# A change to a kernel

A Trainium2 kernel in raw Bass. Each change is traced through the code before it is run; then its result is given, and at the end why.

## The inputs

The reference program's inputs, by name, type and shape:

~~~text
L0_attn_hidden_states: float32 [8, 256, 512]
L0_attn_w_in: float32 [1284, 512]
L0_attn_conv_w: float32 [768, 4]
L0_attn_conv_b: float32 [768]
L0_attn_A_log: float32 [4]
L0_attn_D: float32 [4]
L0_attn_dt_bias: float32 [4]
L0_attn_w_out: float32 [512, 512]
L0_attn_ln1_w: float32 [512]
L0_attn_ln2_w: float32 [512]
L0_attn_gate_w: float32 [1792, 512]
L0_attn_up_w: float32 [1792, 512]
L0_attn_down_w: float32 [512, 1792]
L0_ffn_W_up: float32 [512, 512]
L0_ffn_gate_w: float32 [4, 512]
L0_ffn_expert_bias: float32 [4]
L0_ffn_lora_A: float32 [4, 8, 512]
L0_ffn_lora_B: float32 [4, 512, 8]
~~~

## The kernel

This version passes the check below. Parts that the changes do not touch are left out, as marked.

~~~python
from contextlib import ExitStack
import concourse.bass as bass
from concourse import mybir
F32 = mybir.dt.float32
F16 = mybir.dt.float16
BF16 = mybir.dt.bfloat16
I32 = mybir.dt.int32
ALU = mybir.AluOpType
ACT = mybir.ActivationFunctionType
AX = mybir.AxisListType
P = 128
D = 512
KB = D // P
SEQ = 256
TILES = SEQ // P
GROUPS = 8
H = 4
TAPS = 4
FBLK = 14
XBC = 6
E = 4
# ... lines 22 to 28 stand in the diff
S_MIX = S_DOWN + AHEAD
S_LATE = S_MIX + 3 * (FBLK - EARLY)
S_LIN = 52
UNITS = S_LIN + KB
SLOTS = UNITS + SHIFT
def s_gate(f):
    return S_GU + 2 * f if f < EARLY else S_MIX + 3 * (f - EARLY)
def s_up(f):
    return s_gate(f) + 1
def s_down(f):
    if f < AHEAD:
        return S_DOWN + f
    return S_MIX + 3 * (f - AHEAD) + 2 if f < AHEAD + FBLK - EARLY else S_LATE + f - AHEAD - FBLK + EARLY
ROOT_D = 22.63
ACT_SCALE = 64.0
TOP = 30000.0
BF_SLACK = 1.02
SERIES = 1.0 / 64
TINY = 1e-36
TINY_SQ = 1e-24
EXP_TOP = 204
POW2 = 0x7F800000
class Chain:
    def __init__(self, eng, sem, per, wait=None):
        self.eng, self.sem, self.per, self.wait = eng, sem, per, wait or eng.wait_ge
# ... lines 54 to 62 left out
def build(nc, x, w_in, w_dt, w_out, w_gate, w_up, w_down, w_lin, w_gl, lora_b, cols, rows, ln_rows, out):
# ... lines 64 to 66 left out
    with ctx:
        def sb(name, shape, dt=F32):
            return ctx.enter_context(nc.sbuf_tensor(name, shape, dt))
        def ps(name):
            return ctx.enter_context(nc.psum_tensor(name, [P, 512], F32))
        made = {}
        def sem(name):
            if name not in made:
                made[name] = ctx.enter_context(nc.semaphore(name))
            return made[name]
        W = sb("weights", [P, SLOTS, 512])
        wo = sb("w_out_t", [P, KB, 512])
        Wh = W[:].bitcast(F16).rearrange("p u (s n) -> p u s n", s=2)
        dt_raw = sb("dt_raw", [P, KB, H])[:]
        dt_w = sb("dt_w", [P, 2, KB, H], F16)
        gl_w = sb("gl_w", [P, 2, KB, E + E * R], F16)
        lora_1 = sb("lora_b_1", [4 * E * R, D], BF16)
        lora_2 = sb("lora_b_2", [2 * E * R, D], BF16)
        colt = sb("cols_t", [P, 30])
        conv_w, conv_b = colt[:, 0:24], colt[:, 24:30]
        lnt = sb("ln_rows_t", [P, 2, D])
        rowt = sb("rows_t", [P, 16])
        neg_a = sb("neg_a", [P, H])
        cw = sb("conv_ws", [P, XBC * TAPS])
        ident = sb("ident", [P, P])
        tri = sb("tri", [P, P])
        below = sb("below", [P, P])
        ones = sb("ones", [P, P])
# ... lines 95 to 101 stand in the diff
        h01 = sb("h01", [P, TILES, D])
        hn = sb("hn", [P, TILES, D])
        ht = sb("ht", [P, 2, KB, SEQ], F16)
        pad = sb("conv_pad", [P, XBC, TAPS - 1 + SEQ])
        xbc = sb("xbc", [P, XBC, SEQ])
        sz = sb("silu_z", [P, H, SEQ])
        tok = sb("tok", [P, 3, P])
        stats_a = sb("stats_a", [P, TILES, 6])
        mv_a = sb("mv_a", [P, TILES, 2])
        s_a = sb("small_a", [P, 2, TILES])
        dts = sb("dts", [P, 6, TILES, H])
        a_t = sb("a_t", [P, TILES, H])
        ra = sb("ra", [P, TILES, H, P])
        dec = sb("dec", [P, TILES, H, P])
        w0 = sb("w0", [P, H])
        tdt = hn[:].rearrange("p t (h q) -> p t h q", h=H)
        xw = hn[:, 0].rearrange("p (h q) -> p h q", h=H)
        ce = hn[:, 1].rearrange("p (h q) -> p h q", h=H)
        y = sb("y", [P, H, SEQ])
        ss = sb("sumsq", [P, 2, TILES])
        h2t = sb("h2t", [P, 2, KB, SEQ], F16)
        h1b = sb("h1b", [P, TILES, D])
        sg = sb("sg", [P, 2, SEQ])
# ... lines 125 to 130 left out
        h3t = sb("h3t", [P, 2, KB, SEQ], F16)
        gl_raw = h3t[:, 1].rearrange("p k q -> p (k q)").bitcast(F32)[:, 0:KB * (E + E * R)]\
            .rearrange("p (k n) -> p k n", k=KB)
        lora_raw, lora_rest = h3[:, 0], h3[:, 1]
        square = h3t[:, 0].rearrange("p k q -> p (k q)").bitcast(F32)
        stats_c = sb("stats_c", [P, TILES, 6])
        mv_c = sb("mv_c", [P, TILES, 2])
        s_c = sb("small_c", [P, TILES])
        lg = sb("logits", [P, TILES, E])
        zs = sb("zs", [P, TILES, E * R])
        zr = sb("zr", [P, TILES, E * R])
        zp = sb("z_parts", [P, TILES, 6, E * R], BF16)
        mx = sb("mx", [P, TILES])
        eq = sb("eq", [P, TILES, E])
        seen = sb("seen", [P, TILES, E])
        hot = sb("hot", [P, TILES, E])
        zt_1 = sb("zt_1", [4 * E * R, SEQ], BF16)
        zt_2 = sb("zt_2", [2 * E * R, SEQ], BF16)
        def upper(t):
            return t.bitcast(BF16).rearrange("p (n two) -> p n two", two=2)[:, :, 1]
        GU = [ps("gu0"), ps("gu1")]
        ACC = [ps("acc0"), ps("acc1")]
        WA = [ps("wa0"), ps("wa1"), ps("wa2")]
        WC = ps("wc")
        T_IN, T_GATE, T_UP, T_DOWN, T_LIN = range(5)
# ... lines 156 to 163 stand in the diff
        ln_scale = bound[:, 4:6]
        FS = [(0, EARLY), (EARLY, 7), (7, 11), (11, FBLK)]
        PIECES = [(T_IN, a, a + 2) for a in range(0, 10, 2)]
        PIECES += [(t, a, b) for a, b in FS for t in (T_GATE, T_UP)]
        PIECES += [(T_DOWN, a, b) for a, b in ((0, AHEAD), (AHEAD, 5), (5, 9), (9, 12), (12, FBLK))]
        PIECES += [(T_LIN, 0, KB)]
        SOURCE = {T_IN: w_in, T_GATE: w_gate, T_UP: w_up, T_DOWN: w_down, T_LIN: w_lin}
        SLOT = {T_IN: lambda u: u, T_GATE: s_gate, T_UP: s_up, T_DOWN: s_down, T_LIN: lambda k: S_LIN + k}
        def pieces_of(t):
            return [n for n, p in enumerate(PIECES) if p[0] == t]
        def raw_of(n):
# ... lines 175 to 198 stand in the diff
            return GU[b] if head(g) else WA[b]
        def dt_bank(g):
            return WC if head(g) else WA[2]
        def xw_of(g):
            return first_xw if head(g) else xw
        def ce_of(g):
            return first_ce if head(g) else ce
        def alone(g):
            return isinstance(g, int) and g == GROUPS - 1
        def h3t_bank(g, b):
            return GU[0] if alone(g) and b == 1 else WC
        def u_bank(g, j):
            return ACC[j] if alone(g) else WC
        split, small_split = sem("split"), sem("small_split")
        s_piece = [sem(f"piece{n}_loaded") for n in range(len(PIECES))]
        wo_loaded = sem("wo_loaded")
        small_loaded, lora_loaded = sem("small_loaded"), sem("lora_loaded")
        x_loaded, xc_loaded, stored = sem("x_loaded"), sem("xc_loaded"), sem("stored")
        masks_made = sem("masks_made")
        def prev(g, per, k, eng, s):
            if not (isinstance(g, int) and g == 0):
                eng.wait_ge(s, g * per - per + k)
        block = ctx.enter_context(nc.Block())
# ... lines 222 to 229 left out
        def _(sp):
            def load_piece(n):
                t, a, b = PIECES[n]
# ... lines 233 to 236 left out
            sp.dma_start(lnt[:].rearrange("p t d -> p (t d)"), ln_rows.broadcast_to([P, 2 * D]))\
                .then_inc(small_loaded, 16)
            sp.dma_start(colt[:], cols).then_inc(small_loaded, 16)
            sp.dma_start(rowt[:], rows.broadcast_to([P, 16])).then_inc(small_loaded, 16)
            sp.dma_start(dt_raw, w_dt).then_inc(small_loaded, 16)
            for n in range(pieces_of(T_DOWN)[0]):
                load_piece(n)
            sp.dma_start(wo[:], w_out.rearrange("k p n -> p k n")).then_inc(wo_loaded, 16)
            sp.dma_start(gl_raw, w_gl).then_inc(lora_loaded, 16)
            sp.dma_start(lora_raw, lora_b).then_inc(lora_loaded, 16)
            for n in range(pieces_of(T_DOWN)[0], len(PIECES)):
                load_piece(n)
            def step(a, b, c):
                if a is not None and not (isinstance(a, int) and a == 0):
                    sp.wait_ge(sem("h0_ready"), a * 2)
                    sp.dma_start(xa[:], x_g[a]).then_inc(x_loaded, 16)
                if c is not None:
                    prev(c, 32, 32, sp, stored)
                    if isinstance(c, int) and c == 0:
# ... lines 256 to 263 left out
        def _(pool):
            nc.gpsimd.memset(ident[:], 0.0).then_inc(masks_made, 1)
# ... lines 266 to 272 left out
            nc.gpsimd.affine_select(out=ident[:], in_=ident[:], compare_op=ALU.not_equal, fill=1.0, base=0,
# ... lines 274 to 291 left out
            def a_scan_in(g):
                pool.wait_ge(sem("a_ready"), g + 1)
                for j in range(TILES):
                    if j == 0:
                        prev(g, 3, 3, pool, sem("dec_ps_ready"))
                    nc.gpsimd.tensor_tensor(ra[:, j], tri[:].unsqueeze(1).broadcast_to([P, H, P]),
                                            a_t[:, j].unsqueeze(2).broadcast_to([P, H, P]), ALU.mult)\
                        .then_inc(sem("ra_ready"), 1)
            def a_tdt(g):
                for j in range(TILES):
                    nc.gpsimd.tensor_tensor(tdt[:, j], tri[:].unsqueeze(1).broadcast_to([P, H, P]),
                                            dts[:, 4, j].unsqueeze(2).broadcast_to([P, H, P]), ALU.mult)\
# ... lines 304 to 310 left out
            def a_xw(g):
# ... lines 312 to 314 left out
                nc.gpsimd.tensor_tensor(xw_of(g), tok[:, 0].unsqueeze(1).broadcast_to([P, H, P]),
                                        w0[:].unsqueeze(2).broadcast_to([P, H, P]), ALU.mult)\
# ... lines 317 to 326 left out
            def b_copy(g):
                if not (isinstance(g, int) and g == 0):
# ... lines 329 to 331 left out
            def norm_c(g, n, scale):
                wait_apart(sem("stats_c_ready"), g * 3 + n)
                inv_std(chain_c, s_c[:], mv_c[:, :, 1], 1.0 / scale ** 2, EPS / scale ** 2,
# ... lines 335 to 376 left out
        def _(eng):
# ... lines 378 to 381 left out
            def small_hi(t):
                raw, w = (dt_raw, dt_w) if t == T_IN else (gl_raw, gl_w)
                eng.wait_ge(sem("small_scaled"), 1 + (t == T_LIN))
                nc.scalar.activation(w[:, 0], raw, ACT.Copy).then_inc(sem("small_hi"), 1)
            def upper_halves(units):
                for u in units:
                    t = matrix_of[u]
                    if u >= SHIFT:
                        wait_split(eng, [u - SHIFT])
                    eng.wait_ge(sem("scale_ready"), chain_of[t] + 1)
                    nc.scalar.activation(Wh[:, u, 0], W[:, u + SHIFT], ACT.Copy, scale=sv[:, t:t + 1])\
                        .then_inc(sem("hi_done"), 1)
            def prepare(f):
                for t, units in later.get(f, []):
                    upper_halves(units)
                if f == 12:
                    small_hi(T_LIN)
# ... lines 399 to 405 left out
            def a_conv(g, b):
# ... lines 407 to 413 left out
                for m in range(2):
                    c = 2 * b + m
                    nc.scalar.activation(xbc[:, c], src[:, m * SEQ:(m + 1) * SEQ], ACT.Identity,
                                         bias=conv_b[:, c:c + 1],
                                         scale=cw[:, c * TAPS + TAPS - 1:c * TAPS + TAPS])\
# ... lines 419 to 426 left out
            def a_z(g, b):
                eng.wait_ge(sem("z_ps_ready"), g * 2 + b + 1)
                prev(g, 2, 2, eng, sem("y_ready"))
                nc.scalar.activation(sz[:, 2 * b:2 * b + 2], z_bank(g, b)[:].rearrange("p (m s) -> p m s", m=2),
                                     ACT.Silu, scale=inv_in).then_inc(sem("sz_ready"), 1)
            def a_dt(g):
                eng.wait_ge(sem("dtv_ready"), g + 1)
                chain_a(nc.scalar.activation(dts[:, 1], dts[:, 0], ACT.Abs))
                chain_a(nc.scalar.activation(dts[:, 2], dts[:, 1], ACT.Exp, scale=-1.0))
# ... lines 436 to 454 left out
            def a_sumsq(g, j):
# ... lines 456 to 458 left out
                nc.scalar.activation(hn[:, j], h01[:, j], ACT.Square, accum_out=ss[:, 0, j:j + 1])\
                    .then_inc(sem("sumsq_ready"), 1)
            def a_t2(g):
                for b in range(2):
                    eng.wait_ge(sem("h2t_ps_ready"), g * 2 + b + 1)
                    prev(g, FBLK, FBLK, eng, sem("gu_ready"))
                    nc.scalar.activation(h2t[:, 0, 2 * b:2 * b + 2].rearrange("p k s -> p (k s)"),
                                         WA[1 + b][:], ACT.Copy).then_inc(sem("h2t_hi"), 1)
            def b_silu(g, f):
                eng.wait_ge(sem("gu_ready"), g * FBLK + f + 1)
                if f >= 2:
                    eng.wait_ge(sem("act_ready"), g * FBLK + f - 1)
                else:
                    prev(g, FBLK, FBLK - 1 + f, eng, sem("act_ready"))
                nc.scalar.activation(sg[:, f % 2], GU[f % 2][:, 0:SEQ], ACT.Silu, scale=inv_gate)\
                    .then_inc(sem("sg_ready"), 1)
            def b_hi(g, f):
                eng.wait_ge(sem("prod_ready"), g * FBLK + f + 1)
                if f >= 4:
                    eng.wait_ge(sem("down_done"), g * FBLK + f - 3)
                else:
                    prev(g, FBLK, last_in_slot(f) + 1, eng, sem("down_done"))
# ... lines 481 to 487 left out
            def c_zt(g):
                eng.wait_ge(sem("zt_ps_ready"), g + 1)
                prev(g, 2, 2, eng, sem("u_ps_ready"))
                bank = WC[:].bitcast(BF16)
                nc.scalar.activation(zt_1[:], bank[:, 0:SEQ], ACT.Copy).then_inc(sem("zt_ready"), 1)
                nc.scalar.activation(zt_2[:], bank[0:2 * E * R, SEQ:2 * SEQ], ACT.Copy).then_inc(sem("zt_ready"), 1)
            def c_u(g, j):
                eng.wait_ge(sem("u_ps_ready"), g * 2 + j + 1)
                nc.scalar.activation(h3[:, j], u_bank(g, j)[:], ACT.Copy, scale=inv_lin).then_inc(sem("u_ready"), 1)
# ... lines 497 to 504 left out
            def step(a, b, c):
                if a is not None:
                    chain_a.group(a)
                for f in range(FBLK):
                    if isinstance(a, int) and a == 1:
# ... lines 510 to 513 left out
                    if a is not None and f in A_AT:
                        A_AT[f](a)
                    if c is not None and f in C_AT:
                        C_AT[f](c)
                if a is not None:
                    chain_a.close()
            def first():
                chain_a.group(0)
                prep_a()
                a_t1(0)
                small_hi(T_IN)
                upper_halves(range(0, 9))
                a_conv(0, 0)
                upper_halves([9])
                a_dt(0)
                a_silu(0, 0)
                a_conv(0, 1)
                a_conv(0, 2)
                a_tok(0)
                a_exp(0, 0)
                a_exp(0, 1)
                a_exp(0, 2)
                a_silu(0, 1)
# ... lines 537 to 548 stand in the diff
        @block.vector
        def _(dve):
            setup = Chain(dve, sem("dve_setup"), 0)
            setup.group(0)
            def wait_apart(s, value):
                dve.wait_ge(s, value)
                dve.sem_inc(sem("dve_waited"), 1)
            chain_a = Chain(dve, sem("dve_a"), 20, wait_apart)
            chain_c = Chain(dve, sem("dve_c"), 19, wait_apart)
            def ln_row(n):
                if True:
                    m, r = bound[:, 6 + n:7 + n], bound[:, 8 + n:9 + n]
                    setup(nc.vector.tensor_reduce(m, lnt[:, n], AX.X, ALU.max, apply_absolute_value=True))
                    setup(nc.vector.tensor_scalar(m, m, TINY, ROOT_D / TOP, ALU.max, ALU.mult))
                    setup(nc.vector.reciprocal(r, m))
                    setup(nc.vector.tensor_single_scalar(ln_scale[:, n:n + 1].bitcast(I32), r.bitcast(I32), POW2,
                                                         ALU.bitwise_and))
# ... lines 566 to 591 stand in the diff
            def prep_scale(c):
                t0, t1 = CHAINS[c]
                m, s = big[:, t0:t1], sv[:, t0:t1]
                dve.wait_ge(sem("spread_ready"), c + 1)
                setup(nc.vector.tensor_reduce(m, WC[:, 0:(t1 - t0) * P].rearrange("p (t n) -> p t n", n=P),
                                              AX.X, ALU.max))
                setup(nc.vector.tensor_scalar(m, m, TINY_SQ, BF_SLACK, ALU.max, ALU.mult))
                setup(nc.vector.tensor_single_scalar(m.bitcast(I32), m.bitcast(I32), 24, ALU.logical_shift_right))
                setup(nc.vector.tensor_scalar(m.bitcast(I32), m.bitcast(I32), -1, EXP_TOP, ALU.mult, ALU.add))
                nc.vector.tensor_single_scalar(s.bitcast(I32), m.bitcast(I32), 23, ALU.logical_shift_left)\
                    .then_inc(sem("scale_ready"), 1)
                dve.wait_ge(sem("scale_ready"), c + 1)
            def prep_inverse(c):
                t0, t1 = CHAINS[c]
                s, r = sv[:, t0:t1], iv[:, t0:t1]
                setup(nc.vector.reciprocal(r, s))
                if c == 0:
                    setup(nc.vector.tensor_scalar(r, r, inv_ln[0], None, ALU.mult))
                    setup(nc.vector.tensor_scalar(cw[:], conv_w, inv_in, None, ALU.mult))
                    dve.wait_ge(sem("exp_a_log"), 1)
                    setup(nc.vector.tensor_scalar(neg_a[:], neg_a[:], -1.0, None, ALU.mult))
                if c == 1:
                    setup(nc.vector.tensor_scalar(r, r, inv_ln[1], None, ALU.mult))
                    setup(nc.vector.tensor_scalar(act_scale, inv_gate, inv_up, 2.0 ** 45, ALU.mult, ALU.mult))
                    setup(nc.vector.reciprocal(act_scale, act_scale))
                    setup(nc.vector.tensor_scalar(up_to_act, act_scale, inv_up, None, ALU.mult))
                if c == 2:
                    setup(nc.vector.tensor_scalar(inv_lin, inv_lin, 1.0 / ACT_SCALE, None, ALU.mult))
                    setup(nc.vector.reciprocal(inv_down, act_scale))
                    setup(nc.vector.tensor_scalar(inv_down, inv_down, inv_down_w, None, ALU.mult))
            def prep_small(t, part):
                raw, w, n = (dt_raw, dt_w, 0) if t == T_IN else (gl_raw, gl_w, 1)
                if part == 0:
                    nc.vector.tensor_scalar(raw, raw, sv[:, t:t + 1], None, ALU.mult)\
                        .then_inc(sem("small_scaled"), 1)
                else:
                    dve.wait_ge(sem("small_hi"), 1 + n)
                    nc.vector.tensor_tensor(w[:, 1], raw, w[:, 0], ALU.subtract).then_inc(small_split, 1)
            def prep_lora():
                n = E * R
                setup(nc.vector.tensor_copy(lora_1[:], lora_raw))
                setup(nc.vector.tensor_tensor(lora_rest, lora_raw, lora_1[:], ALU.subtract))
                setup(nc.vector.tensor_copy(lora_2[0:n], lora_rest[0:n]))
                setup(nc.vector.tensor_tensor(lora_2[0:n], lora_rest[0:n], lora_2[0:n], ALU.subtract))
                setup(nc.vector.tensor_copy(lora_2[n:2 * n], lora_raw[n:2 * n]))
# ... lines 637 to 639 left out
            def lower_halves(units):
                for u in units:
                    t = matrix_of[u]
                    dve.wait_ge(sem("hi_done"), u + 1)
                    nc.vector.scalar_tensor_tensor(Wh[:, u, 1], W[:, u + SHIFT], sv[:, t:t + 1], Wh[:, u, 0],
                                                   ALU.mult, ALU.subtract).then_inc(split, 1)
            def prepare(f):
                for t, units in later.get(f, []):
                    lower_halves(units)
                if f == 12:
                    prep_small(T_LIN, 0)
                    prep_small(T_LIN, 1)
# ... lines 652 to 702 left out
            def a_dtv(g):
                dve.wait_ge(sem("dt_ps_ready"), g + 1)
                nc.vector.scalar_tensor_tensor(
                    dts[:, 0], dt_bank(g)[:, 0:TILES * H].rearrange("p (t h) -> p t h", h=H), inv_dt,
                    rowt[:, 8:12].unsqueeze(1).broadcast_to([P, TILES, H]), ALU.mult, ALU.add)\
                    .then_inc(sem("dtv_ready"), 1)
            def a_dt(g):
# ... lines 710 to 721 left out
                nc.vector.tensor_tensor(a_t[:], dts[:, 4], neg_a[:].unsqueeze(1).broadcast_to([P, TILES, H]),
# ... lines 723 to 761 left out
            def b_prod(g, f):
                dve.wait_ge(sem("sg_ready"), g * FBLK + f + 1)
                nc.vector.scalar_tensor_tensor(sg[:, f % 2], GU[f % 2][:, SEQ:2 * SEQ], up_to_act, sg[:, f % 2],
                                               ALU.mult, ALU.mult).then_inc(sem("prod_ready"), 1)
            def b_lo(g, f):
                dve.wait_ge(sem("act_hi"), g * FBLK + f + 1)
                nc.vector.tensor_tensor(act[:, slot(f), 1], sg[:, f % 2], act[:, slot(f), 0], ALU.subtract)\
                    .then_inc(sem("act_ready"), 1)
            def b_mlp(g):
                if isinstance(g, int) and g == 0:
                    wait_split(dve, order)
                dve.wait_ge(sem("h1b_ready"), g + 1)
                for j in range(TILES):
                    if j == 0:
                        dve.wait_ge(sem("acc0_ready"), g + 1)
                    else:
                        dve.wait_ge(sem("down_done"), g * FBLK + FBLK)
                    nc.vector.scalar_tensor_tensor(mlp[:, j], ACC[j][:], inv_down, h1b[:, j], ALU.mult, ALU.add)\
# ... lines 780 to 806 left out
            def c_route(g):
                dve.wait_ge(sem("lg_ps_ready"), g + 1)
                src = WC[:, 0:TILES * (E + E * R)].rearrange("p (t n) -> p t n", t=TILES)
                chain_c(nc.vector.scalar_tensor_tensor(
                    lg[:], src[:, :, 0:E], inv_gl, rowt[:, 12:16].unsqueeze(1).broadcast_to([P, TILES, E]),
                    ALU.mult, ALU.add))
                nc.vector.tensor_copy(zs[:], src[:, :, E:]).then_inc(sem("zs_ready"), 1)
                chain_c(nc.vector.tensor_reduce(mx[:], lg[:], AX.X, ALU.max))
                chain_c(nc.vector.tensor_tensor(eq[:], lg[:], mx[:].unsqueeze(2).broadcast_to([P, TILES, E]),
# ... lines 816 to 830 left out
                hv = hot[:].rearrange("p t e -> p (t e)").unsqueeze(2).broadcast_to([P, TILES * E, R])
                chain_c(nc.vector.tensor_tensor(zv, zv, hv, ALU.mult))
                def copies(t, n):
                    return t.unsqueeze(2).broadcast_to([P, TILES, n, E * R])
# ... lines 835 to 856 left out
            def step(a, b, c):
                if c is not None:
                    chain_c.group(c)
                if a is not None and not (isinstance(a, int) and a == 0):
                    chain_a.group(a)
                    a_stats(a)
                for f in range(FBLK):
                    if isinstance(a, int) and a == 1:
                        prepare(f)
                    if b is not None:
                        b_prod(b, f)
                        b_lo(b, f)
                    if f == 0:
                        if a is not None and not (isinstance(a, int) and a == 0):
                            a_center(a)
                            a_norm(a)
                        if c is not None:
                            c_stats1(c)
                    if a is not None and f in A_AT:
                        A_AT[f](a)
                    if c is not None and f in C_AT:
                        C_AT[f](c)
                if a is not None:
                    a_t2(a)
                    chain_a.close()
                if b is not None:
# ... lines 883 to 891 stand in the diff
                a_stats(0)
                dve.wait_ge(small_loaded, 64)
# ... lines 894 to 903 stand in the diff
                prep_inverse(0)
                prep_small(T_IN, 1)
                lower_halves(range(0, 8))
                a_dtv(0)
                a_conv(0, 0)
# ... lines 909 to 943 stand in the diff
        @block.tensor
        def _(pe):
            def mm(dst, left, right, start, stop):
                return nc.tensor.matmul(dst, left, right, start=start, stop=stop)
            PAIRS = [(0, 0), (0, 1), (1, 0)]
            def split_product(dst, lefts, rights, start=True, stop=True):
                todo = [(lf[a], rt[b]) for lf, rt in zip(lefts, rights) for a, b in PAIRS]
                for n, (lf, rt) in enumerate(todo):
                    last = mm(dst, lf, rt, start and n == 0, stop and n == len(todo) - 1)
                return last
            def weight(u, k):
                return [Wh[:, u, s, k * P:(k + 1) * P] for s in range(2)]
            def tokens(t, k, j=None):
                q = slice(0, SEQ) if j is None else slice(j * P, j * P + P)
                return [t[:, s, k, q] for s in range(2)]
            def transposed(src, bank, b, ready):
                for k in range(2):
                    for j in range(TILES):
                        last = nc.tensor.transpose(bank[:, k * SEQ + j * P:k * SEQ + (j + 1) * P],
                                                   src[:, j, (2 * b + k) * P:(2 * b + k + 1) * P], ident[:])
# ... lines 964 to 978 stand in the diff
                mm(WC[:, 0:(t1 - t0) * P], ones[:], square[:, 0:(t1 - t0) * P], True, True)\
                    .then_inc(sem("spread_ready"), 1)
            def a_t1(g):
                pe.wait_ge(sem("hn_ready"), g * 2 + 2)
                for b in range(2):
                    if b == 0:
                        prev(g, 2, 2, pe, sem("h1_ready"))
                    prev(g, 2, 1, pe, sem("h2t_ready"))
                    transposed(hn, WA[b], b, sem("ht_ps_ready"))
            def channels(g, units, bank, ready):
                for m, u in enumerate(units):
                    if isinstance(g, int) and g == 0:
                        wait_split(pe, [u])
                    last = split_product(bank[:, m * SEQ:(m + 1) * SEQ], [weight(u, k) for k in range(KB)],
                                         [tokens(ht, k) for k in range(KB)])
                last.then_inc(ready, 1)
            def a_in(g, b):
                pe.wait_ge(sem("ht_ready"), g * 2 + 2)
                if b == 0:
                    prev(g, 2, 2, pe, sem("h2t_ready"))
                channels(g, (2 * b, 2 * b + 1), WA[[2, 0, 1][b]], sem("xbc_ps_ready"))
            def a_dt(g):
# ... lines 1001 to 1005 left out
                for j in range(TILES):
                    last = split_product(dt_bank(g)[:, j * H:(j + 1) * H], [tokens(ht, k, j) for k in range(KB)],
                                         [[dt_w[:, s, k] for s in range(2)] for k in range(KB)])
                last.then_inc(sem("dt_ps_ready"), 1)
# ... lines 1010 to 1013 left out
            def a_tok(g):
                pe.wait_ge(sem("xbc_ready"), g * 3 + 1)
                pe.wait_ge(sem("dtv_ready"), g + 1)
                for n, (c, j) in enumerate([(0, 0), (0, 1), (1, 0)]):
                    last = nc.tensor.transpose(WA[2][:, n * P:(n + 1) * P], xbc[:, c, j * P:(j + 1) * P], ident[:])
                last.then_inc(sem("tok_ps_ready"), 1)
            def flat(t):
                return t.rearrange("p h q -> p (h q)")
            def a_dec(g, n):
# ... lines 1023 to 1030 left out
                mm(WA[[0, 1, 0][n]][:], (below if n < TILES else ones)[:], flat(ra[:, min(n, 1)]), True, True)\
                    .then_inc(sem("dec_ps_ready"), 1)
            def a_att(g, j):
# ... lines 1034 to 1039 left out
                mm(WA[[2, 1][j]][:], xbc[:, 1, q], xbc[:, 2:6, q], True, True)\
                    .then_inc(sem("att_ps_ready"), 1)
            def a_state(g):
                pe.wait_ge(sem("attw_ready"), g * 2 + 1)
                pe.wait_ge(sem("xw_ready"), g + 1)
                mm(WA[2][:], tok[:, 2], flat(xw_of(g)), True, True).then_inc(sem("st_ps_ready"), 1)
            def a_y(g, j):
                if j == 0:
# ... lines 1048 to 1050 left out
                    mm(WA[0][:], tok[:, 0], flat(dec[:, 0]), True, True).then_inc(sem("y_ps_ready"), 1)
                else:
# ... lines 1053 to 1055 left out
                    mm(WA[1][:], tok[:, 1], flat(dec[:, 1]), True, False)
                    for h in range(H):
                        last = mm(WA[1][:, h * P:(h + 1) * P], xw_of(g)[:, h], ce_of(g)[:, h], False, h == H - 1)
                    last.then_inc(sem("y_ps_ready"), 1)
            def a_o(g, j):
# ... lines 1061 to 1063 left out
                bank = WA[[2, 0][j]]
                for k in range(KB):
                    last = mm(bank[:], y[:, k, j * P:(j + 1) * P], wo[:, k], k == 0, k == KB - 1)
                last.then_inc(sem("o_ps_ready"), 1)
# ... lines 1068 to 1073 left out
            def b_gu(g, f):
                if f == 0:
                    pe.wait_ge(sem("h2t_ready"), g * 2 + 1)
                if f >= 2:
                    pe.wait_ge(sem("prod_ready"), g * FBLK + f - 1)
                else:
                    prev(g, FBLK, FBLK - 1 + f, pe, sem("prod_ready"))
                for m, u in enumerate((s_gate(f), s_up(f))):
                    if isinstance(g, int) and g == 0:
                        wait_split(pe, [u])
                    for ks in (0, 1), (2, 3):
                        if f == 0 and m == 0 and ks[0] == 2:
                            pe.wait_ge(sem("h2t_ready"), g * 2 + 2)
                        last = split_product(GU[f % 2][:, m * SEQ:(m + 1) * SEQ],
                                             [weight(u, k) for k in ks], [tokens(h2t, k) for k in ks],
                                             start=ks[0] == 0, stop=ks[-1] == KB - 1)
                last.then_inc(sem("gu_ready"), 1)
            def b_down(g, f):
                if f == 0:
                    prev(g, 2, 2, pe, sem("mlp_ready"))
                pe.wait_ge(sem("act_ready"), g * FBLK + f + 1)
                if isinstance(g, int) and g == 0:
                    wait_split(pe, [s_down(f)])
                for j in range(TILES):
                    left = [act[:, slot(f), s, j * P:(j + 1) * P] for s in range(2)]
                    last = split_product(ACC[j][:], [left], [[Wh[:, s_down(f), s] for s in range(2)]],
                                         start=f == 0, stop=f == FBLK - 1)
                    if f == FBLK - 1 and j == 0:
                        last.then_inc(sem("acc0_ready"), 1)
                last.then_inc(sem("down_done"), 1)
            def c_t3(g, b):
# ... lines 1105 to 1107 left out
                elif alone(g):
                    pe.wait_ge(sem("prod_ready"), g * FBLK + FBLK)
# ... lines 1110 to 1112 left out
            def c_logits(g):
                pe.wait_ge(sem("h3t_ready"), g * 2 + 2)
                n = E + E * R
                for j in range(TILES):
                    last = split_product(WC[:, j * n:(j + 1) * n], [tokens(h3t, k, j) for k in range(KB)],
                                         [[gl_w[:, s, k] for s in range(2)] for k in range(KB)])
                last.then_inc(sem("lg_ps_ready"), 1)
            def c_zt(g):
# ... lines 1121 to 1123 left out
                bank = WC[:].bitcast(BF16)
                for j in range(TILES):
                    q = slice(j * P, (j + 1) * P)
                    nc.tensor.transpose(bank[:, q], zp[:, j, 0:4].rearrange("p n r -> p (n r)"), upper(ident[:]))
                    last = nc.tensor.transpose(bank[0:2 * E * R, SEQ:2 * SEQ][:, q],
                                               zp[:, j, 4:6].rearrange("p n r -> p (n r)"), upper(ident[:]))
                last.then_inc(sem("zt_ps_ready"), 1)
                if alone(g):
                    c_linear(g, 1)
            def c_linear(g, j):
                if alone(g):
                    pe.wait_ge(sem("mlp_ready"), g * 2 + 2)
                split_product(u_bank(g, j)[:], [tokens(h3t, k, j) for k in range(KB)],
                              [[Wh[:, S_LIN + k, s] for s in range(2)] for k in range(KB)], stop=False)
            def c_lora(g, j):
                mm(u_bank(g, j)[:], zt_1[:, j * P:(j + 1) * P], lora_1[:], False, False)
                mm(u_bank(g, j)[:], zt_2[:, j * P:(j + 1) * P], lora_2[:], False, True)\
                    .then_inc(sem("u_ps_ready"), 1)
            def c_u(g, j):
                if alone(g):
                    pe.wait_ge(sem("zt_ready"), g * 2 + 2)
                elif j == 0:
                    pe.wait_ge(sem("zt_ready"), g * 2 + 2)
                    c_linear(g, j)
                else:
                    pe.wait_ge(sem("u_ready"), g * 2 + 1)
                    c_linear(g, j)
                c_lora(g, j)
            A_AT = {1: lambda g: a_t1(g), 2: lambda g: a_in(g, 0), 3: lambda g: (a_in(g, 1), a_in(g, 2), a_dt(g)),
                    4: lambda g: a_z(g, 0), 5: lambda g: (a_z(g, 1), a_tok(g)),
                    6: lambda g: (a_dec(g, 0), a_dec(g, 1)), 7: lambda g: (a_att(g, 0), a_dec(g, 2)),
                    8: lambda g: (a_att(g, 1), a_state(g)), 9: lambda g: (a_y(g, 0), a_y(g, 1)),
                    10: lambda g: a_o(g, 0), 11: lambda g: a_o(g, 1), 13: lambda g: a_t2(g)}
            C_AT = {4: lambda g: c_t3(g, 0), 5: lambda g: c_t3(g, 1), 6: lambda g: c_logits(g),
# ... lines 1158 to 1165 stand in the diff
                        pe.wait_ge(sem("lora_split"), 2)
                    if b is not None:
                        b_gu(b, f)
                        if f:
                            b_down(b, f - 1)
                    if a is not None and f in A_AT:
                        A_AT[f](a)
                    if c is not None and f in C_AT:
                        C_AT[f](c)
                if b is not None:
                    b_down(b, FBLK - 1)
            def grams(*ns):
                for n in ns:
                    gram(n)
            def first():
                pe.wait_ge(masks_made, 10)
                grams(*IN[0:3])
                a_t1(0)
                grams(*IN[3:])
                spread(0)
# ... lines 1186 to 1214 stand in the diff
def slot(f):
    return f % RING
def last_in_slot(f):
    return max(b for b in range(FBLK) if slot(b) == slot(f))
_OUT = (2048, 512)
def kernel(**inputs):
    import numpy as np
    import concourse.bacc as bacc
    from concourse.bass_utils import run_bass_kernel_spmd
    a = {n.replace("L0_", ""): np.asarray(v) for n, v in inputs.items()}
    def by_output(w, blocks):
        return w.reshape(blocks, P, KB, P).transpose(0, 3, 2, 1)
    w_in = a["attn_w_in"]
    z_rows, xbc_rows, dt_rows = np.split(w_in, [H * P, H * P + XBC * P])
    gl = np.concatenate([a["ffn_gate_w"], a["ffn_lora_A"].reshape(E * R, D)])
    arrays = {
        "x": a["attn_hidden_states"].reshape(-1, D),
        "w_in": by_output(np.concatenate([xbc_rows, z_rows]), XBC + H),
        "w_dt": dt_rows.T.reshape(KB, P, H).transpose(1, 0, 2),
        "w_out": a["attn_w_out"].T.reshape(KB, P, D),
        "w_gate": by_output(a["attn_gate_w"], FBLK),
        "w_up": by_output(a["attn_up_w"], FBLK),
        "w_down": a["attn_down_w"].T.reshape(FBLK, P, D),
        "w_lin": a["ffn_W_up"].T.reshape(KB, P, D),
        "w_gl": gl.T.reshape(KB, P, E + E * R).transpose(1, 0, 2),
# ... lines 1240 to 1254 left out
~~~

## The check

Each version is built for the chip and then run in the instruction-level simulator with its race detector on. The run must end, and the outputs must be finite and agree with the reference within bounds. A version can fail by a data race, a semaphore race, a deadlock, NaN or inf, wrong values, a read of memory that it has not written, or a refusal by the build. The simulator fills memory that was never written with NaN and refuses most reads of bytes that still belong to an earlier tile.

## Change 1, to the kernel above

~~~diff
--- before.py
+++ after.py
@@ -22,7 +22,7 @@
 R = 8
 EPS = 1e-5
 SHIFT = 4
-EARLY = 3
+EARLY = 4
 AHEAD = 1
 S_GU = 10
 S_DOWN = S_GU + 2 * EARLY
@@ -95,7 +95,7 @@
         sv = sb("scale_v", [P, 5])
         iv = sb("scale_inv", [P, 5])
         big = sb("biggest", [P, 5])
-        norms = sb("norms", [P, 21])
+        small_top = sb("small_top", [P, 2])
         bound = sb("bound", [P, 10])
         c_half = sb("minus_half", [P, 4])
         xa = sb("xa", [P, TILES, D])
@@ -156,8 +156,6 @@
         inv_in, inv_gate, inv_up, inv_down_w, inv_lin = [iv[:, t:t + 1] for t in range(5)]
         inv_dt, inv_gl = inv_in, inv_lin
         CHAINS = [(T_IN, T_GATE), (T_GATE, T_DOWN), (T_DOWN, T_LIN + 1)]
-        NORM_COLS = [(0, 6), (6, 10), (10, 14), (14, 19), (19, 21)]
-        DT_COL, GL_COL = 5, 20
         act_scale = bound[:, 0:1]
         up_to_act = bound[:, 1:2]
         inv_down = bound[:, 2:3]
@@ -175,24 +173,21 @@
             t, a, b = PIECES[n]
             first, step = SLOT[t](a) + SHIFT, SLOT[t](a + 1) - SLOT[t](a) if b > a + 1 else 1
             return W[:, first:first + step * (b - a - 1) + 1:step]
-        def norm_col(n):
-            t = PIECES[n][0]
-            return NORM_COLS[t][0] + pieces_of(t).index(n)
         IN, GATE, UP, DOWN, LIN = [pieces_of(t) for t in range(5)]
         def slots(t, *us):
             return [SLOT[t](u) for u in us]
         later = {f: [(T_GATE, slots(T_GATE, f + EARLY)), (T_UP, slots(T_UP, f + EARLY)),
                      (T_DOWN, slots(T_DOWN, f + AHEAD))] for f in range(FBLK - EARLY)}
-        later[11] = [(T_DOWN, slots(T_DOWN, 12, 13))]
+        later[FBLK - EARLY] = [(T_DOWN, slots(T_DOWN, *range(FBLK - EARLY + AHEAD, FBLK)))]
         later[12] = [(T_LIN, slots(T_LIN, 0, 1, 2, 3))]
         order = list(range(UNITS))
-        gram_order = IN + [n for m in range(4) for n in (GATE[m], UP[m])] + DOWN + LIN
         chain_of = {t: c for c, (a, b) in enumerate(CHAINS) for t in range(a, b)}
         matrix_of = {SLOT[t](u): t for t, a, b in PIECES for u in range(a, b)}
         def wait_split(eng, units):
             eng.wait_ge(split, max(units) + 1)
-        def gram_bank(n):
-            return ACC[gram_order.index(n) % 2]
+        def gram_of(t):
+            bank, at = {T_IN: (0, 0), T_GATE: (0, 1), T_UP: (1, 1), T_DOWN: (0, 2), T_LIN: (1, 2)}[t]
+            return ACC[bank][:, at * P:(at + 1) * P]
         def head(g):
             return isinstance(g, int) and g == 0
         def z_bank(g, b):
@@ -537,12 +532,13 @@
                 a_silu(0, 2)
                 a_z(0, 0)
                 a_z(0, 1)
+                upper_halves(range(S_GU, S_GU + 4))
                 a_state(0)
+                upper_halves(range(S_GU + 4, S_GU + 7))
                 a_sumsq(0, 0)
                 a_sumsq(0, 1)
-                upper_halves(range(S_GU, S_GU + 3))
+                upper_halves(range(S_GU + 7, S_MIX))
                 a_t2(0)
-                upper_halves(range(S_GU + 3, S_MIX))
                 chain_a.close()
             first()
             steps(eng, step)
@@ -566,26 +562,20 @@
                     setup(nc.vector.reciprocal(m, ln_scale[:, n:n + 1]))
                     setup(nc.vector.tensor_scalar(lnt[:, n], lnt[:, n], ln_scale[:, n:n + 1], None, ALU.mult))
             inv_ln = [bound[:, 6:7], bound[:, 7:8]]
-            def prep_norms(n):
-                t, a, b = PIECES[n]
-                m = gram_order.index(n)
-                dve.wait_ge(sem("gram_ready"), m + 1)
-                nc.vector.tensor_tensor_reduce(
-                    out=square[:, 0:(b - a) * P].rearrange("p (u n) -> p u n", n=P),
-                    in0=gram_bank(n)[:, 0:(b - a) * P].rearrange("p (u n) -> p u n", n=P),
-                    in1=ident[:].unsqueeze(1).broadcast_to([P, b - a, P]), scale=1.0, scalar=0.0,
-                    op0=ALU.mult, op1=ALU.max, accum_out=norms[:, norm_col(n):norm_col(n) + 1])\
-                    .then_inc(sem("gram_read"), 1)
-                dve.wait_ge(sem("gram_read"), m + 1)
-            def small_max(raw, col):
-                m = norms[:, col:col + 1]
+            def prep_norms(t):
+                dve.wait_ge(sem("gram_ready"), t + 1)
+                setup(nc.vector.tensor_reduce(big[:, t:t + 1], gram_of(t), AX.X, ALU.max))
+                if t in (T_IN, T_LIN):
+                    top = small_top[:, t // T_LIN:t // T_LIN + 1]
+                    setup(nc.vector.tensor_tensor(big[:, t:t + 1], big[:, t:t + 1], top, ALU.max))
+            def small_max(raw, n):
+                m = small_top[:, n:n + 1]
                 setup(nc.vector.tensor_reduce(m, raw, AX.XY, ALU.max, apply_absolute_value=True))
                 setup(nc.vector.tensor_tensor(m, m, m, ALU.mult))
             def prep_diag(c):
                 t0, t1 = CHAINS[c]
                 for t in range(t0, t1):
-                    a, b = NORM_COLS[t]
-                    setup(nc.vector.tensor_reduce(big[:, t:t + 1], norms[:, a:b], AX.X, ALU.max))
+                    prep_norms(t)
                 for t in range(t0, t1):
                     nc.vector.tensor_scalar(square[:, (t - t0) * P:(t - t0 + 1) * P], ident[:], big[:, t:t + 1],
                                             None, ALU.mult).then_inc(sem("diag_ready"), 1)
@@ -883,9 +873,6 @@
                     b_mlp(b)
                 if c is not None:
                     chain_c.close()
-            def norms_of(*ns):
-                for n in ns:
-                    prep_norms(n)
             def first():
                 dve.wait_ge(masks_made, 10)
                 chain_a.group(0)
@@ -894,10 +881,9 @@
                 ln_row(0)
                 a_center(0)
                 a_norm(0)
-                small_max(dt_raw, DT_COL)
-                norms_of(*IN[0:3])
+                small_max(dt_raw, 0)
+                ln_row(1)
                 a_t1(0)
-                norms_of(*IN[3:])
                 prep_diag(0)
                 prep_scale(0)
                 prep_small(T_IN, 0)
@@ -909,35 +895,31 @@
                 a_dt(0)
                 lower_halves(range(8, S_GU))
                 a_conv(0, 1)
+                prep_diag(1)
                 a_conv(0, 2)
-                norms_of(GATE[0], UP[0])
+                prep_scale(1)
                 a_dec(0, 0)
                 a_dec(0, 1)
                 a_att(0, 0)
                 a_att(0, 1)
-                norms_of(GATE[1], UP[1])
+                lower_halves(range(S_GU, S_GU + 2))
                 a_y(0, 0)
                 a_h0(0)
+                lower_halves(range(S_GU + 2, S_GU + 4))
                 a_y(0, 1)
-                norms_of(GATE[2], UP[2])
-                ln_row(1)
+                prep_inverse(1)
+                lower_halves(range(S_GU + 4, S_GU + 6))
                 a_h1(0, 0)
-                norms_of(GATE[3], UP[3])
-                prep_diag(1)
+                dve.wait_ge(lora_loaded, 32)
+                small_max(gl_raw, 1)
+                prep_diag(2)
                 a_h1(0, 1)
-                prep_scale(1)
-                dve.wait_ge(lora_loaded, 32)
-                small_max(gl_raw, GL_COL)
-                norms_of(*DOWN, *LIN)
-                lower_halves(range(S_GU, S_GU + 3))
+                prep_scale(2)
+                prep_inverse(2)
                 a_h2(0, 0)
                 a_h2(0, 1)
-                prep_diag(2)
-                prep_inverse(1)
+                lower_halves(range(S_GU + 6, S_MIX))
                 a_t2(0)
-                prep_scale(2)
-                prep_inverse(2)
-                lower_halves(range(S_GU + 3, S_MIX))
                 chain_a.close()
             first()
             steps(dve, step)
@@ -964,15 +946,14 @@
                 last.then_inc(ready, 1)
             def gram(n):
                 t, a, b = PIECES[n]
-                m = gram_order.index(n)
                 pe.wait_ge(s_piece[n], 16)
-                if m >= 2:
-                    pe.wait_ge(sem("gram_read"), m - 1)
                 for u in range(a, b):
                     for k in range(KB):
                         v = upper(W[:, SLOT[t](u) + SHIFT])[:, k * P:(k + 1) * P]
-                        last = mm(gram_bank(n)[:, (u - a) * P:(u - a + 1) * P], v, v, k == 0, k == KB - 1)
-                last.then_inc(sem("gram_ready"), 1)
+                        last = mm(gram_of(t), v, v, n == pieces_of(t)[0] and u == a and k == 0,
+                                  n == pieces_of(t)[-1] and u == b - 1 and k == KB - 1)
+                if n == pieces_of(t)[-1]:
+                    last.then_inc(sem("gram_ready"), 1)
             def spread(c):
                 t0, t1 = CHAINS[c]
                 pe.wait_ge(sem("diag_ready"), t1)
@@ -1158,8 +1139,6 @@
                     7: lambda g: c_zt(g), 8: lambda g: c_u(g, 0), 9: lambda g: c_u(g, 1)}
             def step(a, b, c):
                 for f in range(FBLK):
-                    if isinstance(b, int) and b == 0 and f == 0:
-                        pe.wait_ge(sem("gram_read"), len(PIECES))
                     if isinstance(c, int) and c == 0 and f == 4:
                         wait_split(pe, range(S_LIN, UNITS))
                         pe.wait_ge(small_split, 2)
@@ -1186,29 +1165,29 @@
                 a_dt(0)
                 a_in(0, 0)
                 a_in(0, 1)
+                grams(GATE[0], UP[0])
                 a_in(0, 2)
-                grams(GATE[0], UP[0])
+                grams(GATE[1], UP[1])
                 a_z(0, 0)
                 a_tok(0)
+                grams(GATE[2], UP[2], GATE[3], UP[3])
                 a_dec(0, 0)
                 a_dec(0, 1)
                 a_dec(0, 2)
+                spread(1)
                 a_z(0, 1)
                 a_att(0, 0)
                 a_att(0, 1)
-                grams(GATE[1], UP[1])
+                grams(*DOWN)
                 a_y(0, 0)
                 a_state(0)
-                grams(GATE[2], UP[2])
                 a_y(0, 1)
+                grams(*LIN)
                 pe.wait_ge(wo_loaded, 16)
                 a_o(0, 0)
-                grams(GATE[3], UP[3])
-                spread(1)
+                spread(2)
                 a_o(0, 1)
-                grams(*DOWN, *LIN)
                 a_t2(0)
-                spread(2)
             first()
             steps(pe, step)
 RING = 4
~~~

### Trace

1. The diff, hunk by hunk.
   - Constants: `EARLY` goes 3 to 4. It feeds `S_DOWN`, `S_MIX`, `S_LATE`, `s_gate`, `s_down`, `FS`, `PIECES`.
   - Buffers: `norms` [P, 21] becomes `small_top` [P, 2].
   - `NORM_COLS`, `DT_COL`, `GL_COL` go.
   - `norm_col`, `gram_order`, `gram_bank` go. `gram_of` gives each matrix 128 columns of `ACC[0]` or `ACC[1]`. `later` entries change.
   - Scalar engine: `upper_halves` for slots 10 to 18 move in `first`.
   - Vector: `prep_norms(t)` reduces a whole Gram block into `big`. `small_max` writes `small_top`. `gram_read` disappears, and `first` is reordered.
   - Tensor: `gram` accumulates one group per matrix, with `gram_ready` once per matrix. The `gram_read` waits go, and `grams` and `spread` move.

2. Do the Gram groups share a bank while open? `gram_of` puts IN, GATE, DOWN in `ACC[0]` at columns 0, 128, 256, and UP, LIN in `ACC[1]` at 128, 256. The Trainium skill's PSUM page says a start clears the written-bits of the whole bank on the quadrants it writes, and leaves the data. Order in `first`: all IN, then GATE and UP alternating in different banks, then all DOWN, then all LIN. GATE's start falls after IN's last matmul, and DOWN's after GATE's last. No open group is cleared.

3. Does VectorE read an ACC bank while TensorE writes it? `gram_ready` counts IN 1, GATE 2, UP 3, DOWN 4, LIN 5; `prep_norms(t)` waits t + 1.
   - IN: read at value 1. The next write to `ACC[0]` is GATE, queued behind `spread(0)`, which waits `diag_ready` 1, itself incremented after the read.
   - GATE: read at 2 while UP[3] fills `ACC[1]`. DOWN's grams stand behind `spread(1)`, which waits `diag_ready` 3.
   - DOWN: read at 4; LIN fills `ACC[1]`. `b_down` stands behind `spread(2)`, waiting for 5.

   The removed `gram_read` waits are replaced by these.

4. Can `spread` overwrite WC or `square` too early? `spread(1)` follows `a_tok(0)`, which waits `dtv_ready`, so the `dt_bank` read of WC has ended. `prep_diag(1)` writes `square` after `prep_scale(0)` waited for `spread_ready` 1. `prep_diag(2)` follows `prep_scale(1)` in the same way. Closed.

5. Who fills `small_top`? `small_max(dt_raw, 0)` precedes `prep_diag(0)`, and `small_max(gl_raw, 1)` precedes `prep_diag(2)`. The index `t // T_LIN` is 0 for t = 0 and 1 for t = 4. The column is written before it is read.

6. Does dropping the identity mask change the bound? A Gram entry is at most the largest diagonal one, by Cauchy-Schwarz, so the maximum remains a diagonal entry. Summing units makes that bound larger by up to 14 in square, so scales shrink by about two bits. The hi and lo fp16 pair keeps ample resolution. No overflow follows.

7. New slot numbers with `EARLY` 4 and `AHEAD` 1: `S_GU` 10, `S_DOWN` 18, `S_MIX` 19, `S_LATE` 19 + 30 = 49, `S_LIN` 52. `s_gate` is 10, 12, 14, 16, then 19, 22, up to 46 for f = 13; `s_up` is one more. `s_down(0)` = 18. For 1 <= f < 11 it is 19 + 3(f - 1) + 2: f = 1 gives 21, f = 9 gives 45, f = 10 gives 48. For f >= 11 it is 49 + f - 11, so 49, 50, 51. All 56 units are distinct, and the conversion order is dense. `later[10]` covers downs 11, 12, 13.

8. Do the load pieces still have one step each? `raw_of` uses only `SLOT[t](a + 1) - SLOT[t](a)`.
   - GATE (0, 4): 10, 12, 14, 16, step 2. GATE (4, 7): 19, 22, 25, step 3. Regular.
   - DOWN (1, 5): 21, 24, 27, 30. DOWN (5, 9): 33 to 42. Regular.
   - DOWN (9, 12): 45, 48, 49. The step taken is 3, while the last gap is 1.
   - DOWN (12, 14): 50, 51, step 1.

   The DOWN list `((0, AHEAD), (AHEAD, 5), (5, 9), (9, 12), (12, FBLK))` is not altered. With `EARLY` 3 the slots of 9, 10, 11 were 43, 46, 49, which were regular; the change moved the break from 12 to 11 without moving the piece edge.

9. Following DOWN (9, 12): `first` = 45 + 4 = 49, so the slice is `W[:, 49:56:3]`, raw slots 49, 52, 55. It has three entries, so the shape agrees and no bounds check trips (60 slots exist). Unit 11 should be at 49 + 4 = 53 and lands at 55. Piece (12, 14) has `first` = 54 and covers 54, 55. Both pieces therefore name raw slot 55, one with down block 11 and the other with down block 13.

10. Does anything order these two loads? `for n in range(pieces_of(T_DOWN)[0], len(PIECES)): load_piece(n)` issues them next to each other from the SP queue, each with its own `s_piece[n]`. The body of `load_piece` is left out; `raw_of` is the printed destination helper, and no wait between pieces is printed. The Trainium skill's DMA page states that two DMAs through the same engine or queue are not ordered in their writes, and that only the completion semaphore orders them. So two writes to slot 55 are unordered.

11. What reads slot 53? `gram` for piece (9, 12) takes `W[:, SLOT[t](u) + SHIFT]` for u = 9, 10, 11: slots 49, 52, 53. The other loaders cover LIN at 56 to 59 and downs at 54, 55. The fp16 halves of unit 53 are written only much later, by `upper_halves` and `lower_halves`. Thus the Gram reads slot 53 unwritten, which is NaN in the simulator, on every schedule. This comes after `s_piece` of (9, 12) reaches 16 and after PE's `spread(1)`, hence usually after the next load has been issued.

12. Remaining places: vector `lower_halves` 10 to 18 each wait `hi_done`, and the scalar side waits `scale_ready` 2, which `prep_scale(1)` gives before the first of them. The scalar `upper_halves(range(10, 14))` needs splits at most 9, done before. No cycle appears.

13. Weighing: the Gram arithmetic and bank sharing hold. The stale piece boundary yields two faults, both certain: unordered DMA writes to raw slot 55, and a read of unwritten slot 53. The overlapping writes occur at the load stage, ahead of the Gram that reads the hole, so the forecast is a data race first, with the unwritten read as the close alternative.

Verdict before the run: it fails with a data race (chance of passing: 3 in 100).

### Result

The version failed with a data race.

~~~text
RaceCondition: Single-core race (core 0)
WRITE(weights) without proper synchronization with prior op WRITE(weights) that updates piece16_loaded to 16, but this WRITE only waited on piece16_loaded >= 0. Both are SDMA packets (numbered per (queue, engine) ring, over the whole run, in the order their producers registered them): prior is packets on HWDGE queue of SP (qSPDynamicHW) engines 0,1,2,3,4,5,6,7,8,9,10,11,12,13,14,15 (#24 on engine 0); current is packets on HWDGE queue of SP (qSPDynamicHW) engines 0,1,2,3,4,5,6,7,8,9,10,11,12,13,14,15 (#25 on engine 0): same ring (engine 0), but no packet from #24 up to (not including) #25 carri [cut]
Prior Instruction I-76 :  SP DMACopy out=[dt.float32@weights_set+25088:[[30720, 128], [1536, 3], [1, 512]]] in=[dt.float32@in_w_down_set+589824:[[512, 128], [65536, 3], [1, 512]]] queue=qSPDynamicHW mode=Copy oob_is_err=True cce_op=AluOpType.bypass single_packet=False ant_dge_precooked=True  update:S[piece16_loaded]+=16
Current Instruction I-77 :  SP DMACopy out=[dt.float32@weights_set+27648:[[30720, 128], [512, 2], [1, 512]]] in=[dt.float32@in_w_down_set+786432:[[512, 128], [65536, 2], [1, 512]]] queue=qSPDynamicHW mode=Copy oob_is_err=True cce_op=AluOpType.bypass single_packet=False ant_dge_precooked=True  update:S[piece17_loaded]+=16
~~~

## Trying a fix

Steps 8 to 10 found this. `piece16_loaded` writes from 25088 = 49 x 512 with step 1536, reaching slot 55; `piece17_loaded` writes from 27648 = 54 x 512, covering 54 and 55. The message is cut. The piece edge must follow the break in `s_down`, leaving slot numbers unchanged.

~~~diff
--- before.py
+++ after.py
@@ -164,5 +164,6 @@
         PIECES = [(T_IN, a, a + 2) for a in range(0, 10, 2)]
         PIECES += [(t, a, b) for a, b in FS for t in (T_GATE, T_UP)]
-        PIECES += [(T_DOWN, a, b) for a, b in ((0, AHEAD), (AHEAD, 5), (5, 9), (9, 12), (12, FBLK))]
+        TAIL = FBLK - EARLY + AHEAD
+        PIECES += [(T_DOWN, a, b) for a, b in ((0, AHEAD), (AHEAD, 5), (5, 9), (9, TAIL), (TAIL, FBLK))]
         PIECES += [(T_LIN, 0, KB)]
         SOURCE = {T_IN: w_in, T_GATE: w_gate, T_UP: w_up, T_DOWN: w_down, T_LIN: w_lin}
~~~

`TAIL` is 11: piece (9, 11) covers raw slots 49 and 52, and (11, 14) covers 53, 54 and 55, so the writes are disjoint and the Gram's unwritten slot 53 is filled. The piece and semaphore counts and the buffer sizes stay. The gate pieces keep one step each. What could still be hidden is a wait cycle around `spread(1)` in left-out waits, or a loss of accuracy from the summed Gram bound; both look unlikely. Chance of passing: 88 in 100.

The patched version passed the check.

The pass confirms that moving the piece edge to `TAIL` cures both faults: the contested raw slot 55 and the unwritten slot 53. The patched version was not run on a chip. The feared wait cycle and accuracy failure did not appear. No ordering is added and nothing of the change is given up. The lower edge stays the literal 9, so `EARLY` 6 with `AHEAD` 1 would make `(9, TAIL)` empty.

## Why change 1 failed

The rule comes from the code: `raw_of(n)` gives a piece one step, `SLOT[t](a + 1) - SLOT[t](a)`, so the slots of a piece must be evenly spaced. With `EARLY` 3 the down blocks 9, 10 and 11 were evenly spaced, which protected the literal piece edge at 12. A chip would be harmed as well: by the code, slot 53 never receives block 11, and slot 55 is contested.

The trace in hindsight. The decisive steps are 8 to 10.

One step is false. Step 12 says of slots 10 to 18 that "the scalar side waits `scale_ready` 2, which `prep_scale(1)` gives". Slot 18 is `s_down(0)`, whose chain is 2, so it waits for 3, given by `prep_scale(2)`. That still precedes `lower_halves(range(S_GU + 6, S_MIX))`, so no hang follows.

Step 10 rested on the left-out `load_piece`; the message settles that I-77 does not wait for piece 16 to land. The unwritten read of slot 53 in step 11 was not reached in the failing run; the patched version loads 53 through `(TAIL, FBLK)` and lacks it. That pass also covers the Gram bank sharing of steps 2 and 3 in the simulator.

To carry over. When a constant moves the break in a slot formula, evaluate the slots of every DMA piece and check that each piece addressed by start and single step is still evenly spaced and overlaps no other piece.
